# A change to a kernel

A Trainium2 kernel in Tile. Each change is traced through the code before it is run; then its result is given, and at the end why.

## The inputs

From the reference program:

~~~python
kernel_name = 'mk_prb_d1_jaxref_r4_d96c4e'
~~~

The reference program's inputs, by name, type and shape:

~~~text
L0_attn_x: float32 [8, 512, 256]
L0_attn_Wg: float32 [256, 256]
L0_attn_bg: float32 [256]
L0_attn_Wv: float32 [256, 256]
L0_attn_bv: float32 [256]
L0_attn_Wd: float32 [256, 256]
L0_attn_bd: float32 [256]
L0_ffn_Wg: float32 [8, 256]
L0_ffn_bg: float32 [8]
L0_ffn_bias: float32 [8]
L0_ffn_W1: float32 [8, 1024, 256]
L0_ffn_b1: float32 [8, 1024]
L0_ffn_W2: float32 [8, 256, 1024]
L0_ffn_b2: float32 [8, 256]
L0_ffn_Ws1: float32 [1024, 256]
L0_ffn_bs1: float32 [1024]
L0_ffn_Ws2: float32 [256, 1024]
L0_ffn_bs2: float32 [256]
~~~

## The kernel

This version passes the check below.

~~~python
from contextlib import ExitStack
import concourse.bass as bass
import concourse.tile as tile
from concourse import mybir
from concourse.masks import make_identity, make_upper_triangular
from concourse._compat import with_exitstack
F32 = mybir.dt.float32
FR = mybir.dt.float32r
I32 = mybir.dt.int32
AF = mybir.ActivationFunctionType
ALU = mybir.AluOpType
AX = mybir.AxisListType
PSUM = bass.MemoryType.PSUM
DRAM = bass.MemoryType.DRAM
P = 128
D = 256
KD = D // P
B = 8
S = 512
T = B * S
NT = T // P
TB = S // P
E = 8
H = 1024
MH = H // P
ST = 256
SH = ST // P
SHIFT = 8
NJ = 2 * T // ST + E - 1
NS = NJ * ST
NSH = T // ST
WF = 4 * H
EPS = 1e-5
N_BEFORE = 7
class InOrder:
    def __init__(self, tc, engine):
        self.tc, self.engine = tc, engine
    def __getattr__(self, name):
        op = getattr(self.engine, name)
        def call(*args, **kwargs):
            return self.tc.keep_in_program_order(op(*args, **kwargs))
        return call
@with_exitstack
def scan_moe_kernel(ctx, tc, x, wa, ba, wg, gb, wcat, b2, out):
    nc = tc.nc
    pe, dve, act, pool, sp = (
        InOrder(tc, e) for e in (nc.tensor, nc.vector, nc.scalar, nc.gpsimd, nc.sync)
    )
    cst = ctx.enter_context(tc.tile_pool(name="cst", bufs=1))
    s8 = ctx.enter_context(tc.tile_pool(name="s8", bufs=4))
    s4 = ctx.enter_context(tc.tile_pool(name="s4", bufs=13))
    s2 = ctx.enter_context(tc.tile_pool(name="s2", bufs=8))
    s1 = ctx.enter_context(tc.tile_pool(name="s1", bufs=3))
    small = ctx.enter_context(tc.tile_pool(name="small", bufs=4))
    ps_t = ctx.enter_context(tc.tile_pool(name="ps_t", bufs=2, space=PSUM))
    ps_h = ctx.enter_context(tc.tile_pool(name="ps_h", bufs=4, space=PSUM))
    ps_y = ctx.enter_context(tc.tile_pool(name="ps_y", bufs=2, space=PSUM))
    dr = ctx.enter_context(tc.tile_pool(name="dr", bufs=1, space=DRAM))
    def t8(name, tag):
        return s8.tile([P, 2, 1024], FR, tag=tag, name=name)
    def t4(name, dt=F32):
        return s4.tile([P, 1024], dt, tag="s4", name=name)
    def t2(name, dt=F32):
        return s2.tile([P, 512], dt, tag="s2", name=name)
    def tp(name):
        return ps_t.tile([P, 512], F32, tag="tp", name=name)
    def hp(name):
        return ps_h.tile([P, 512], F32, tag="hp", name=name)
    def yp(name):
        return ps_y.tile([P, 512], F32, tag="yp", name=name)
    xnd = dr.tile([T, D], F32, name="xnd")
    tab = dr.tile([P, NS // P], I32, name="tab")
    yg = dr.tile([NS, D], F32, name="yg")
    xts = [dr.tile([P, 2, KD, ST], F32, name=f"xts{t}") for t in range(NSH)]
    def split(hl, raw, n=1024):
        act.copy(hl[:, 0, :n], raw[:, :n])
        dve.tensor_tensor(hl[:, 1, :n], raw[:, :n], hl[:, 0, :n].bitcast(F32), ALU.subtract)
    xacc = cst.tile([P, NT, D], F32, name="xacc")
    xv = x.rearrange("(i p) d -> p i d", p=P)
    def load_x(b):
        sp.dma_start(xacc[:, b * TB : (b + 1) * TB, :], xv[:, b * TB : (b + 1) * TB, :])
    def load_w(name, src, raws):
        for c in range(4):
            raw = t4(f"raw{name}_{c}")
            sp.dma_start(raw, src(c * 1024, (c + 1) * 1024))
            raws[c] = raw
        b1 = small.tile([P, MH], F32, tag="b1", name=f"b1{name}")
        sp.dma_start(b1, src(WF, WF + MH))
        return b1
    def shared_src(a, b):
        return wcat[E, :, a:b]
    load_x(0)
    wgp = cst.tile([P, KD, P], F32, name="wgp")
    pool.memset(wgp, 0.0)
    act.dma_start(wgp[:, :, :E], wg.rearrange("p (k e) -> p k e", k=KD))
    gbr = cst.tile([P, 2, E], F32, name="gbr")
    act.dma_start(gbr, gb.partition_broadcast(P))
    bat = cst.tile([P, 4 * KD], F32, name="bat")
    act.dma_start(bat, ba)
    wa_raw = [t4("wa_raw0"), t4("wa_raw1")]
    for n in range(2):
        sp.dma_start(wa_raw[n][:, :768], wa[:, n * 768 : (n + 1) * 768])
    for b in range(1, B):
        load_x(b)
    epst = cst.tile([P, 1], F32, name="epst")
    pool.memset(epst, EPS)
    ident = cst.tile([P, P], F32, name="ident")
    make_identity(nc, ident)
    tri = cst.tile([P, P], F32, name="tri")
    make_upper_triangular(nc, tri, 1.0, diag=False)
    ones = cst.tile([P, P], F32, name="ones")
    pool.memset(ones, 1.0)
    iot_i = cst.tile([1, NJ], I32, name="iot_i")
    pool.iota(iot_i, pattern=[[1, NJ]], base=0, channel_multiplier=0)
    iot = cst.tile([1, NJ], F32, name="iot")
    pool.tensor_copy(iot, iot_i)
    tok = cst.tile([P, NT], I32, name="tok")
    pool.iota(tok, pattern=[[P, NT]], base=0, channel_multiplier=1)
    tab_s = cst.tile([P, NS // P], I32, name="tab_s")
    pool.memset(tab_s, 0)
    pool.dma_start(tab, tab_s)
    wgx = cst.tile([P, KD, P], FR, name="wgx")
    gbs = cst.tile([P, E], F32, name="gbs")
    mv = cst.tile([P, NT, 2], F32, name="mv")
    sd = cst.tile([P, NT], F32, name="sd")
    rs = cst.tile([P, NT], F32, name="rs")
    xn, xt = {}, {}
    sps = yp("sps").rearrange("p (i w) -> p i w", w=2 * E)
    def stats(b):
        st = small.tile([P, TB, 6], F32, tag="st", name=f"st{b}")
        for i in range(TB):
            dve.bn_stats(st[:, i], xacc[:, b * TB + i, :])
        for i in range(TB):
            dve.bn_aggr(mv[:, b * TB + i], st[:, i])
    def scale(b0, b1):
        i0, i1 = b0 * TB, b1 * TB
        act.activation(sd[:, i0:i1], mv[:, i0:i1, 1], AF.Sqrt, bias=epst)
        dve.reciprocal(rs[:, i0:i1], sd[:, i0:i1])
    def norm(b):
        xb = t4(f"xn{b}")
        for i in range(TB):
            ti = b * TB + i
            dve.tensor_scalar(
                xb[:, i * D : (i + 1) * D], xacc[:, ti, :],
                mv[:, ti, 0:1], rs[:, ti : ti + 1], ALU.subtract, ALU.mult,
            )
        sp.dma_start(
            xnd[b * S : (b + 1) * S, :].rearrange("(i p) d -> p i d", p=P),
            xb.rearrange("p (i d) -> p i d", d=D),
        )
        xn[b] = xb
    def trans(b):
        xb = xn.pop(b)
        xt[b] = t8(f"xt{b}", "hh").rearrange("p h (k t) -> p h k t", k=KD)
        for k in range(KD):
            pt = tp(f"pt{b}_{k}")
            for i in range(TB):
                pe.transpose(
                    pt[:, i * P : (i + 1) * P], xb[:, i * D + k * P : i * D + (k + 1) * P], ident
                )
            act.copy(xt[b][:, 0, k], pt)
            dve.tensor_tensor(xt[b][:, 1, k], pt, xt[b][:, 0, k].bitcast(F32), ALU.subtract)
        for h in range(S // ST):
            sp.dma_start(
                xts[b * (S // ST) + h], xt[b][:, :, :, h * ST : (h + 1) * ST].bitcast(F32)
            )
    lg = {}
    def logits(b):
        lt = hp(f"lt{b}")
        n = 0
        for k in range(KD):
            for a in range(2):
                pe.matmul(lt, wgx[:, k], xt[b][:, a, k], start=n == 0, stop=n == 2 * KD - 1)
                n += 1
        lg[b] = t2(f"lg{b}")
        act.copy(lg[b][: 2 * E], lt[: 2 * E])
    def logits_out(b):
        l = lg.pop(b)
        for i in range(TB):
            pe.transpose(
                sps[:, b * TB + i, :], l[: 2 * E, i * P : (i + 1) * P], ident[: 2 * E, : 2 * E]
            )
    wts = [cst.tile([P, NT], F32, name=f"wt{k}") for k in range(2)]
    posi = [cst.tile([P, NT], I32, name=f"posi{k}") for k in range(2)]
    eidx = cst.tile([1, NJ], I32, name="eidx")
    def ie(v):
        return v.rearrange("p e i -> p i e")
    def over_e(v):
        return v[:, None, :].to_broadcast([P, E, NT])
    def over_i(v):
        return v[:, :, None].to_broadcast([P, E, NT])
    def route_choice():
        ra, rb, rc = t4("ra"), t4("rb"), t4("rc")
        def r(tl, n):
            return tl[:, n * 256 : (n + 1) * 256].rearrange("p (e i) -> p e i", e=E)
        sc, eq, m1h, m2h = (r(ra, n) for n in range(4))
        cc, s2v, mm, cs = (r(rb, n) for n in range(4))
        krank, segm = r(rc, 0), r(rc, 1)
        for e in range(E):
            pool.memset(krank[:, e, :], float(E - e))
        pool.memset(segm, 1.0)
        pool.memset(segm[:, :, 0:1], 0.0)
        dve.tensor_tensor(
            eq, sps[:, :, E:].rearrange("p i e -> p e i"), over_i(gbs), ALU.add
        )
        dve.tensor_tensor(sc, sps[:, :, :E].rearrange("p i e -> p e i"), eq, ALU.add)
        act.activation(sc, sc, AF.Sigmoid)
        for k, (src, hot) in enumerate(((sc, m1h), (s2v, m2h))):
            cm = small.tile([P, NT], F32, tag="cm", name=f"cm{k}")
            dve.tensor_reduce(wts[k], ie(src), AX.X, ALU.max)
            dve.tensor_tensor(eq, src, over_e(wts[k]), ALU.is_equal)
            dve.tensor_tensor(cc, eq, krank, ALU.mult)
            dve.tensor_reduce(cm, ie(cc), AX.X, ALU.max)
            dve.tensor_tensor(hot, cc, over_e(cm), ALU.is_equal)
            if k == 0:
                dve.scalar_tensor_tensor(s2v, hot, -2.0, sc, ALU.mult, ALU.add)
        dve.tensor_tensor(mm, m1h, m2h, ALU.add)
        rsum = small.tile([P, E], F32, tag="rsum", name="rsum", bufs=1)
        dve.tensor_reduce(rsum, mm, AX.X, ALU.add)
        dve.tensor_tensor_scan(
            cs.rearrange("p e i -> p (e i)"), segm.rearrange("p e i -> p (e i)"),
            mm.rearrange("p e i -> p (e i)"), 0.0, ALU.mult, ALU.add,
        )
        return rc, rsum, cs, m1h, m2h, eq, cc
    def route_slots(rc, rsum, cs, m1h, m2h, pf, pr):
        pps = yp("pps")
        pe.matmul(pps[:, :E], ones, rsum, start=True, stop=True)
        pe.matmul(pps[:, E : 2 * E], tri, rsum, start=True, stop=True)
        def sm(name, dt=F32):
            return small.tile([P, E], dt, tag=name, name=name, bufs=1)
        ni, ntl, cum, base = sm("ni", I32), sm("ntl"), sm("cum"), sm("base")
        dve.tensor_scalar(ni, pps[:, :E], float(ST - 1), None, ALU.add)
        dve.tensor_single_scalar(ni, ni, SHIFT, ALU.logical_shift_right)
        dve.tensor_copy(ntl, ni)
        dve.tensor_tensor_scan(cum, ones[:, :E], ntl, 0.0, ALU.mult, ALU.add)
        dve.tensor_tensor(base, cum, ntl, ALU.subtract)
        dve.tensor_scalar(base, base, float(ST), -1.0, ALU.mult, ALU.add)
        dve.tensor_tensor(base, base, pps[:, E : 2 * E], ALU.add)
        dve.tensor_tensor(pf, cs, over_i(base), ALU.add)
        post = [small.tile([P, NT], I32, tag=f"post{k}", name=f"post{k}", bufs=1) for k in range(2)]
        for k, hot in enumerate((m1h, m2h)):
            psf = small.tile([P, NT], F32, tag="cm", name=f"psf{k}")
            row = small.tile([P, NT], I32, tag="cmi", name=f"row{k}", bufs=2)
            dve.tensor_tensor(pr, pf, hot, ALU.mult)
            dve.tensor_reduce(psf, ie(pr), AX.X, ALU.add)
            dve.tensor_copy(posi[k], psf)
            dve.tensor_single_scalar(row, posi[k], P - 1, ALU.bitwise_and)
            dve.tensor_single_scalar(post[k], posi[k], 7, ALU.logical_shift_right)
            dve.scalar_tensor_tensor(post[k], row, float(NS // P), post[k], ALU.mult, ALU.add)
        ec = rc[0:1, 512 : 512 + NJ * E].rearrange("p (j e) -> p j e", e=E)
        dve.tensor_tensor(
            ec, iot[:, :, None].to_broadcast([1, NJ, E]),
            cum[0:1, None, :].to_broadcast([1, NJ, E]), ALU.is_ge,
        )
        ef = small.tile([1, NJ], F32, tag="ef", name="ef", bufs=1)
        dve.tensor_reduce(ef, ec, AX.X, ALU.add)
        dve.tensor_scalar(eidx, ef, float(E - 1), None, ALU.min)
        flat = tab.rearrange("p (c o) -> (p c) o", o=1)
        for ti in range(NT):
            for k in range(2):
                ins = pool.indirect_dma_start(
                    out=flat, out_offset=bass.IndirectOffsetOnAxis(ap=post[k][:, ti : ti + 1], axis=0),
                    in_=tok[:, ti : ti + 1], in_offset=None,
                    bounds_check=NS - 1,
                ).ins
                tc.declare_no_dep(ins, group="scatter", reason="slots are distinct")
                tc.add_to_no_dep_group("scatter", ins)
        pool.dma_start(tab_s, tab)
    war = []
    def wa_hl(w, a, k, et):
        o = (w * KD + k) * D + et * P
        return war[o // 768][:, a, o % 768 : o % 768 + P]
    acts, hs = {}, {}
    def scan_mm(b, et):
        got = []
        for w, fn in enumerate((AF.Sigmoid, AF.Tanh, AF.Sigmoid)):
            ph = hp(f"pa{b}_{et}_{w}")
            n = 0
            for k in range(KD):
                for a, wl in ((0, 0), (1, 0), (0, 1)):
                    pe.matmul(
                        ph, wa_hl(w, wl, k, et), xt[b][:, a, k], start=n == 0, stop=n == 3 * KD - 1
                    )
                    n += 1
            sa = t2(f"sa{b}_{et}_{w}")
            act.activation(sa, ph, fn, bias=bat[:, w * KD + et : w * KD + et + 1])
            got.append(sa)
        acts[b, et] = got
    def scan_run(b, et):
        g, v, d = acts.pop((b, et))
        dve.tensor_scalar(d, d, 0.998, 0.001, ALU.mult, ALU.add)
        dve.tensor_tensor(g, g, v, ALU.mult)
        dve.tensor_tensor_scan(v, d, g, 0.0, ALU.mult, ALU.add)
        hs[b, et] = v
    def scan_bias(b, et):
        v = hs[b, et]
        act.activation(v, v, AF.Identity, bias=bat[:, 3 * KD + et : 3 * KD + et + 1])
    def scan_out(b):
        for et in range(KD):
            v = hs.pop((b, et))
            pt = tp(f"ph{b}_{et}")
            for i in range(TB):
                pe.transpose(pt[:, i * P : (i + 1) * P], v[:, i * P : (i + 1) * P], ident)
            xs = xacc[:, b * TB : (b + 1) * TB, et * P : (et + 1) * P]
            dve.tensor_tensor(xs, pt.rearrange("p (i e) -> p i e", e=P), xs, ALU.add)
    def layer1(name, half, w, b1, xt):
        hf = t4(f"hf{name}_{half}")
        wv = w[half].rearrange("p h (c k f) -> p h c k f", c=2, k=KD)
        for c in range(2):
            ph = hp(f"ph{name}_{half}_{c}")
            for q in range(2):
                n = 0
                for k in range(KD):
                    for a, wl in ((0, 0), (1, 0), (0, 1)):
                        pe.matmul(
                            ph[:, q * ST : (q + 1) * ST],
                            wv[:, wl, c, k, q * P : (q + 1) * P],
                            xt[:, a, k],
                            start=n == 0, stop=n == 3 * KD - 1,
                        )
                        n += 1
            for q in range(2):
                m = half * 4 + c * 2 + q
                act.activation(
                    hf[:, (c * 2 + q) * ST : (c * 2 + q + 1) * ST],
                    ph[:, q * ST : (q + 1) * ST], AF.Gelu, bias=b1[:, m : m + 1],
                )
        return hf
    def split_h(name, half, hf):
        hh = t8(f"hh{name}_{half}", "hh")
        if half == 0:
            act.copy(hh[:, 0], hf)
        else:
            dve.tensor_copy(hh[:, 0], hf)
        dve.tensor_tensor(hh[:, 1], hf, hh[:, 0].bitcast(F32), ALU.subtract)
        return hh
    def layer2(name, w, hl):
        py = yp(f"py{name}")
        for s in range(SH):
            n = 0
            for m in range(MH):
                wv = w[2 + m // 4].rearrange("p h (m d) -> p h m d", m=4)[:, :, m % 4]
                hv = hl[m // 4].rearrange("p h (m t) -> p h m t", m=4)[:, :, m % 4]
                for a, wl in ((0, 0), (0, 1), (1, 0)):
                    pe.matmul(
                        py[:, s * D : (s + 1) * D],
                        hv[:, a, s * P : (s + 1) * P], wv[:, wl],
                        start=n == 0, stop=n == 3 * MH - 1,
                    )
                    n += 1
        return py
    parts = [0] * NSH
    def part_done(t):
        parts[t] += 1
        if parts[t] == 2:
            sp.dma_start(
                out[t * ST : (t + 1) * ST, :].rearrange("(s p) d -> p s d", p=P),
                xacc[:, t * SH : (t + 1) * SH, :],
            )
    def gather(t):
        yt = t4(f"yt{t}").rearrange("p (s k d) -> p s k d", s=SH, k=2)
        for s in range(SH):
            ti = t * SH + s
            for k in range(2):
                pool.indirect_dma_start(
                    out=yt[:, s, k, :], out_offset=None, in_=yg,
                    in_offset=bass.IndirectOffsetOnAxis(ap=posi[k][:, ti : ti + 1], axis=0),
                    bounds_check=NS - 1,
                )
        return t, yt
    def combine(t, yt):
        for s in range(SH):
            ti = t * SH + s
            for k in range(2):
                dve.scalar_tensor_tensor(
                    xacc[:, ti], yt[:, s, k], wts[k][:, ti : ti + 1], xacc[:, ti], ALU.mult, ALU.add
                )
        part_done(t)
    class Shared:
        def __init__(self, t, first):
            self.t, self.name, self.head = t, f"s{t}", first or self
            self.w, self.raws = {}, {}
        def load(self):
            if self.head is self:
                self.b1 = load_w(self.name, shared_src, self.raws)
        def load_bias(self):
            pass
        def load_rows(self):
            rows = t4(f"xs{self.t}", FR)
            sp.dma_start(rows.bitcast(F32), xts[self.t].rearrange("p h k t -> p (h k t)"))
            self.xt = rows.rearrange("p (h k t) -> p h k t", h=2, k=KD)
        def split(self, c):
            if self.head is self:
                self.w[c] = t8(f"w{self.name}_{c}", "w1" if c < 2 else "w2")
                split(self.w[c], self.raws.pop(c))
        def prepare(self):
            pass
        def first(self, half):
            if half == 0:
                self.hf, self.hl = [], []
            self.hf.append(layer1(self.name, half, self.head.w, self.head.b1, self.xt))
        def split_h(self, half):
            self.hl.append(split_h(self.name, half, self.hf[half]))
        def second(self):
            py = layer2(self.name, self.head.w, self.hl)
            xs = xacc[:, self.t * SH : (self.t + 1) * SH, :]
            dve.tensor_tensor(xs, py.rearrange("p (s d) -> p s d", s=SH), xs, ALU.add)
            part_done(self.t)
    class Routed(Shared):
        def __init__(self, j):
            self.t, self.name, self.head = j, f"e{j}", self
            self.w, self.raws = {}, {}
        def load(self):
            ev = nc.sync.value_load(eidx[0:1, self.t : self.t + 1], min_val=0, max_val=E - 1)
            self.b1 = load_w(
                self.name,
                lambda a, b: wcat[bass.ds(ev, 1), :, a:b].rearrange("o p f -> p (o f)"),
                self.raws,
            )
            self.ev = ev
        def load_bias(self):
            self.bb = s1.tile([P, D], F32, tag="bb", name=f"bb{self.t}")
            sp.dma_start(
                self.bb, b2[bass.ds(self.ev, 1), :].rearrange("o d -> (o d)").partition_broadcast(P)
            )
        def load_rows(self):
            self.rows = s2.tile([P, SH, D], F32, tag="s2", name=f"xr{self.t}")
            for s in range(SH):
                c = self.t * SH + s
                pool.indirect_dma_start(
                    out=self.rows[:, s, :], out_offset=None, in_=xnd,
                    in_offset=bass.IndirectOffsetOnAxis(ap=tab_s[:, c : c + 1], axis=0),
                    bounds_check=T - 1,
                )
        def prepare(self):
            pt = tp(f"px{self.t}").rearrange("p (k t) -> p k t", k=KD)
            for k in range(KD):
                for s in range(SH):
                    pe.transpose(
                        pt[:, k, s * P : (s + 1) * P], self.rows[:, s, k * P : (k + 1) * P], ident
                    )
            self.xt = t4(f"xe{self.t}", FR).rearrange("p (h k t) -> p h k t", h=2, k=KD)
            act.copy(self.xt[:, 0], pt)
            dve.tensor_tensor(self.xt[:, 1], pt, self.xt[:, 0].bitcast(F32), ALU.subtract)
        def second(self):
            py = layer2(self.name, self.w, self.hl)
            ys = s2.tile([P, SH, D], F32, tag="s2", name=f"ys{self.t}")
            dve.tensor_tensor(
                ys, py.rearrange("p (s d) -> p s d", s=SH),
                self.bb[:, None, :].to_broadcast([P, SH, D]), ALU.add,
            )
            pool.dma_start(
                yg[self.t * ST : (self.t + 1) * ST, :].rearrange("(s p) d -> p s d", p=P), ys
            )
    jobs = []
    for t in range(N_BEFORE):
        jobs.append(Shared(t, jobs[0] if t else None))
    jobs += [Routed(j) for j in range(NJ)]
    again = N_BEFORE + NJ
    for t in range(N_BEFORE, NSH):
        jobs.append(Shared(t, jobs[again] if t > N_BEFORE else None))
    act.activation(sd[:, :1], epst, AF.Sqrt, bias=epst)
    act.copy(wgx, wgp)
    pool.tensor_tensor(wgx[:, :, E : 2 * E], wgp[:, :, :E], wgx[:, :, :E].bitcast(F32), ALU.subtract)
    stats(0)
    scale(0, 1)
    for n in range(2):
        war.append(t8(f"war{n}", "w1"))
        act.copy(war[n][:, 0, :768], wa_raw[n][:, :768])
        pool.tensor_tensor(
            war[n][:, 1, :768], wa_raw[n][:, :768], war[n][:, 0, :768].bitcast(F32), ALU.subtract
        )
    norm(0)
    trans(0)
    logits(0)
    stats(1)
    scale(1, 2)
    norm(1)
    jobs[0].load()
    turn = [(1,), (2,), (3,), (4,), (5, 6), (7,), (), (), ()]
    stat = [(2, 3), (4,), (5,), (6, 7), (), (), (), ()]
    for b in range(B):
        new = turn[b]
        scan_mm(b, 0)
        if b < 6:
            for n in turn[b - 1] if b else (0,):
                logits_out(n)
        if b > 0:
            scan_bias(b - 1, 1)
        for n in new[:1]:
            trans(n)
        for n in new[1:]:
            norm(n)
        if b == 6:
            chosen = route_choice()
        if b == 7:
            route_slots(*chosen)
        scan_run(b, 0)
        scan_mm(b, 1)
        scan_bias(b, 0)
        for n in new[1:]:
            trans(n)
        for n in new:
            logits(n)
        for n in stat[b]:
            stats(n)
        if b in (0, 2, 3):
            scale(*{0: (2, 4), 2: (4, 6), 3: (6, 8)}[b])
        for n in turn[b + 1][:1]:
            norm(n)
        scan_run(b, 1)
        if b > 0:
            scan_out(b - 1)
        if b == 5:
            logits_out(7)
        if b == 2:
            dve.tensor_tensor(gbs, gbr[:, 0], gbr[:, 1], ALU.add)
        if b in (3, 5, 6, 7):
            jobs[0].split({3: 0, 5: 1, 6: 2, 7: 3}[b])
        if b == 4:
            jobs[0].load_rows()
            jobs[1].load_rows()
    scan_bias(B - 1, 1)
    todo, got = list(range(NSH)), []
    for n, job in enumerate(jobs):
        nxt = jobs[n + 1] if n + 1 < len(jobs) else None
        if n + 2 < len(jobs):
            jobs[n + 2].load()
            jobs[n + 2].load_rows()
        if nxt:
            nxt.load_bias()
            nxt.split(0)
        job.first(0)
        job.split_h(0)
        if nxt:
            nxt.split(1)
        job.first(1)
        if nxt:
            nxt.prepare()
        job.split_h(1)
        if n == 0:
            scan_out(B - 1)
        else:
            jobs[n - 1].second()
        if nxt:
            nxt.split(2)
            nxt.split(3)
        if n >= again:
            for t, yt in got:
                combine(t, yt)
            got = [gather(t) for t in todo[:2]]
            del todo[:2]
    jobs[-1].second()
def kernel(**inputs):
    import numpy as np
    import concourse.bacc as bacc
    from concourse.bass_utils import run_bass_kernel_spmd as run
    a = {k: np.asarray(v) for k, v in inputs.items()}
    def kt(w):
        return w.reshape(KD, P, -1).transpose(1, 0, 2)
    arrays = {}
    arrays["x"] = a["L0_attn_x"].reshape(T, D)
    arrays["wa"] = np.concatenate(
        [kt(a[f"L0_attn_{n}"]).reshape(P, -1) for n in ("Wg", "Wv", "Wd")], axis=1
    )
    arrays["ba"] = np.concatenate(
        [a[f"L0_attn_{n}"].reshape(KD, P).T for n in ("bg", "bv", "bd")]
        + [a["L0_ffn_bs2"].reshape(KD, P).T],
        axis=1,
    )
    arrays["wg"] = kt(a["L0_ffn_Wg"].T).reshape(P, -1)
    arrays["gb"] = np.stack([a["L0_ffn_bg"], a["L0_ffn_bias"]])
    w1 = np.concatenate([a["L0_ffn_W1"], a["L0_ffn_Ws1"][None]])
    w2 = np.concatenate([a["L0_ffn_W2"], a["L0_ffn_Ws2"][None]])
    b1 = np.concatenate([a["L0_ffn_b1"], a["L0_ffn_bs1"][None]])
    w1 = w1.reshape(E + 1, 4, H // 4, KD, P).transpose(0, 4, 1, 3, 2).reshape(E + 1, P, -1)
    w2 = w2.reshape(E + 1, D, MH, P).transpose(0, 3, 2, 1).reshape(E + 1, P, -1)
    b1 = b1.reshape(E + 1, MH, P).transpose(0, 2, 1)
    arrays["wcat"] = np.concatenate([w1, w2, b1], axis=2)
    arrays["b2"] = a["L0_ffn_b2"]
    arrays = {f"in_{k}": np.ascontiguousarray(v) for k, v in arrays.items()}
    nc = bacc.Bacc("TRN2", target_bir_lowering=False, num_devices=1)
    args = [
        nc.dram_tensor(k, v.shape, mybir.dt.from_np(v.dtype), kind="ExternalInput").ap()
        for k, v in arrays.items()
    ]
    o = nc.dram_tensor("out_0", (T, D), F32, kind="ExternalOutput").ap()
    with tile.TileContext(nc, schedule_with_timeline_sim=True) as tc:
        scan_moe_kernel(tc, *args, o)
    r = run(nc, [arrays], core_ids=[0])
    return r.results[0]["out_0"].reshape(B, S, D)
~~~

## The check

Each version is built for the chip and then run in the instruction-level simulator with its race detector on. The run must end, and the outputs must be finite and agree with the reference within bounds. A version can fail by a data race, a semaphore race, a deadlock, NaN or inf, wrong values, a read of memory that it has not written, or a refusal by the build. The simulator fills memory that was never written with NaN and refuses most reads of bytes that still belong to an earlier tile. Tile gives a tile its slot at its first write; tiles of one tag take their slots in the order in which the code first writes them, while other ready work may be reordered; a deadlock over slots is found when the kernel is built.

## Change 1, to the kernel above

~~~diff
--- before.py
+++ after.py
@@ -31,7 +31,8 @@
 NSH = T // ST
 WF = 4 * H
 EPS = 1e-5
-N_BEFORE = 7
+TAKE = 4
+N_BEFORE = 12
 class InOrder:
     def __init__(self, tc, engine):
         self.tc, self.engine = tc, engine
@@ -70,7 +71,7 @@
         return ps_y.tile([P, 512], F32, tag="yp", name=name)
     xnd = dr.tile([T, D], F32, name="xnd")
     tab = dr.tile([P, NS // P], I32, name="tab")
-    yg = dr.tile([NS, D], F32, name="yg")
+    yk = dr.tile([2 * T + P, D], F32, name="yk")
     xts = [dr.tile([P, 2, KD, ST], F32, name=f"xts{t}") for t in range(NSH)]
     def split(hl, raw, n=1024):
         act.copy(hl[:, 0, :n], raw[:, :n])
@@ -114,11 +115,12 @@
     pool.iota(iot_i, pattern=[[1, NJ]], base=0, channel_multiplier=0)
     iot = cst.tile([1, NJ], F32, name="iot")
     pool.tensor_copy(iot, iot_i)
-    tok = cst.tile([P, NT], I32, name="tok")
-    pool.iota(tok, pattern=[[P, NT]], base=0, channel_multiplier=1)
+    dest = cst.tile([P, 2 * NT], I32, name="dest")
+    pool.iota(dest, pattern=[[P, 2 * NT]], base=0, channel_multiplier=1)
     tab_s = cst.tile([P, NS // P], I32, name="tab_s")
-    pool.memset(tab_s, 0)
+    pool.iota(tab_s, pattern=[[0, NS // P]], base=2 * T, channel_multiplier=1)
     pool.dma_start(tab, tab_s)
+    tok = cst.tile([P, NS // P], I32, name="tok")
     wgx = cst.tile([P, KD, P], FR, name="wgx")
     gbs = cst.tile([P, E], F32, name="gbs")
     mv = cst.tile([P, NT, 2], F32, name="mv")
@@ -181,7 +183,6 @@
                 sps[:, b * TB + i, :], l[: 2 * E, i * P : (i + 1) * P], ident[: 2 * E, : 2 * E]
             )
     wts = [cst.tile([P, NT], F32, name=f"wt{k}") for k in range(2)]
-    posi = [cst.tile([P, NT], I32, name=f"posi{k}") for k in range(2)]
     eidx = cst.tile([1, NJ], I32, name="eidx")
     def ie(v):
         return v.rearrange("p e i -> p i e")
@@ -240,12 +241,13 @@
         post = [small.tile([P, NT], I32, tag=f"post{k}", name=f"post{k}", bufs=1) for k in range(2)]
         for k, hot in enumerate((m1h, m2h)):
             psf = small.tile([P, NT], F32, tag="cm", name=f"psf{k}")
-            row = small.tile([P, NT], I32, tag="cmi", name=f"row{k}", bufs=2)
+            slot = small.tile([P, NT], I32, tag="slot", name=f"slot{k}", bufs=2)
+            row = small.tile([P, NT], I32, tag="row", name=f"row{k}", bufs=2)
             dve.tensor_tensor(pr, pf, hot, ALU.mult)
             dve.tensor_reduce(psf, ie(pr), AX.X, ALU.add)
-            dve.tensor_copy(posi[k], psf)
-            dve.tensor_single_scalar(row, posi[k], P - 1, ALU.bitwise_and)
-            dve.tensor_single_scalar(post[k], posi[k], 7, ALU.logical_shift_right)
+            dve.tensor_copy(slot, psf)
+            dve.tensor_single_scalar(row, slot, P - 1, ALU.bitwise_and)
+            dve.tensor_single_scalar(post[k], slot, 7, ALU.logical_shift_right)
             dve.scalar_tensor_tensor(post[k], row, float(NS // P), post[k], ALU.mult, ALU.add)
         ec = rc[0:1, 512 : 512 + NJ * E].rearrange("p (j e) -> p j e", e=E)
         dve.tensor_tensor(
@@ -260,12 +262,13 @@
             for k in range(2):
                 ins = pool.indirect_dma_start(
                     out=flat, out_offset=bass.IndirectOffsetOnAxis(ap=post[k][:, ti : ti + 1], axis=0),
-                    in_=tok[:, ti : ti + 1], in_offset=None,
+                    in_=dest[:, k * NT + ti : k * NT + ti + 1], in_offset=None,
                     bounds_check=NS - 1,
                 ).ins
                 tc.declare_no_dep(ins, group="scatter", reason="slots are distinct")
                 tc.add_to_no_dep_group("scatter", ins)
         pool.dma_start(tab_s, tab)
+        dve.tensor_single_scalar(tok, tab_s, T - 1, ALU.bitwise_and)
     war = []
     def wa_hl(w, a, k, et):
         o = (w * KD + k) * D + et * P
@@ -357,23 +360,18 @@
                 out[t * ST : (t + 1) * ST, :].rearrange("(s p) d -> p s d", p=P),
                 xacc[:, t * SH : (t + 1) * SH, :],
             )
-    def gather(t):
-        yt = t4(f"yt{t}").rearrange("p (s k d) -> p s k d", s=SH, k=2)
-        for s in range(SH):
-            ti = t * SH + s
-            for k in range(2):
-                pool.indirect_dma_start(
-                    out=yt[:, s, k, :], out_offset=None, in_=yg,
-                    in_offset=bass.IndirectOffsetOnAxis(ap=posi[k][:, ti : ti + 1], axis=0),
-                    bounds_check=NS - 1,
-                )
+    def fetch(t):
+        yt = t4(f"yt{t}").rearrange("p (k s d) -> p k s d", s=SH, k=2)
+        for k in range(2):
+            r0 = k * T + t * ST
+            sp.dma_start(yt[:, k], yk[r0 : r0 + ST, :].rearrange("(s p) d -> p s d", p=P))
         return t, yt
     def combine(t, yt):
         for s in range(SH):
             ti = t * SH + s
             for k in range(2):
                 dve.scalar_tensor_tensor(
-                    xacc[:, ti], yt[:, s, k], wts[k][:, ti : ti + 1], xacc[:, ti], ALU.mult, ALU.add
+                    xacc[:, ti], yt[:, k, s], wts[k][:, ti : ti + 1], xacc[:, ti], ALU.mult, ALU.add
                 )
         part_done(t)
     class Shared:
@@ -429,7 +427,7 @@
                 c = self.t * SH + s
                 pool.indirect_dma_start(
                     out=self.rows[:, s, :], out_offset=None, in_=xnd,
-                    in_offset=bass.IndirectOffsetOnAxis(ap=tab_s[:, c : c + 1], axis=0),
+                    in_offset=bass.IndirectOffsetOnAxis(ap=tok[:, c : c + 1], axis=0),
                     bounds_check=T - 1,
                 )
         def prepare(self):
@@ -449,9 +447,14 @@
                 ys, py.rearrange("p (s d) -> p s d", s=SH),
                 self.bb[:, None, :].to_broadcast([P, SH, D]), ALU.add,
             )
-            pool.dma_start(
-                yg[self.t * ST : (self.t + 1) * ST, :].rearrange("(s p) d -> p s d", p=P), ys
-            )
+            for s in range(SH):
+                c = self.t * SH + s
+                ins = pool.indirect_dma_start(
+                    out=yk, out_offset=bass.IndirectOffsetOnAxis(ap=tab_s[:, c : c + 1], axis=0),
+                    in_=ys[:, s, :], in_offset=None, bounds_check=2 * T + P - 1,
+                ).ins
+                tc.declare_no_dep(ins, group="results", reason="each row has one slot; no one reads the last P")
+                tc.add_to_no_dep_group("results", ins)
     jobs = []
     for t in range(N_BEFORE):
         jobs.append(Shared(t, jobs[0] if t else None))
@@ -477,46 +480,33 @@
     scale(1, 2)
     norm(1)
     jobs[0].load()
-    turn = [(1,), (2,), (3,), (4,), (5, 6), (7,), (), (), ()]
     stat = [(2, 3), (4,), (5,), (6, 7), (), (), (), ()]
     for b in range(B):
-        new = turn[b]
+        n = b + 1
         scan_mm(b, 0)
-        if b < 6:
-            for n in turn[b - 1] if b else (0,):
-                logits_out(n)
+        logits_out(b)
         if b > 0:
             scan_bias(b - 1, 1)
-        for n in new[:1]:
+        if n < B:
             trans(n)
-        for n in new[1:]:
-            norm(n)
-        if b == 6:
-            chosen = route_choice()
-        if b == 7:
-            route_slots(*chosen)
         scan_run(b, 0)
         scan_mm(b, 1)
         scan_bias(b, 0)
-        for n in new[1:]:
-            trans(n)
-        for n in new:
+        if n < B:
             logits(n)
-        for n in stat[b]:
-            stats(n)
+        for m in stat[b]:
+            stats(m)
         if b in (0, 2, 3):
             scale(*{0: (2, 4), 2: (4, 6), 3: (6, 8)}[b])
-        for n in turn[b + 1][:1]:
-            norm(n)
+        if n + 1 < B:
+            norm(n + 1)
         scan_run(b, 1)
         if b > 0:
             scan_out(b - 1)
-        if b == 5:
-            logits_out(7)
         if b == 2:
             dve.tensor_tensor(gbs, gbr[:, 0], gbr[:, 1], ALU.add)
-        if b in (3, 5, 6, 7):
-            jobs[0].split({3: 0, 5: 1, 6: 2, 7: 3}[b])
+        if 3 <= b < B - 1:
+            jobs[0].split(b - 3)
         if b == 4:
             jobs[0].load_rows()
             jobs[1].load_rows()
@@ -540,16 +530,21 @@
         job.split_h(1)
         if n == 0:
             scan_out(B - 1)
+            chosen = route_choice()
         else:
             jobs[n - 1].second()
+        if n == 1:
+            route_slots(*chosen)
         if nxt:
             nxt.split(2)
             nxt.split(3)
         if n >= again:
             for t, yt in got:
                 combine(t, yt)
-            got = [gather(t) for t in todo[:2]]
-            del todo[:2]
+            got = [fetch(t) for t in todo[:TAKE]]
+            del todo[:TAKE]
+    for t, yt in got:
+        combine(t, yt)
     jobs[-1].second()
 def kernel(**inputs):
     import numpy as np
~~~

### Trace

1. Hunks in order.
- `TAKE = 4`, `N_BEFORE = 12`: job list; `again` = 12 + 39 = 51 (NJ = 32 + 7 = 39), 55 jobs, four shared jobs after the routed ones.
- `yg` becomes `yk`, [2T + P, D] = [8320, 256] in DRAM.
- `dest` iota [128, 64]; `tab_s` filled by iota; new `tok` [128, 78].
- `posi` removed; `slot`, `row` in `small`, bufs=2.
- The scatter writes `dest` columns into `tab`; `tok = tab_s & (T - 1)`.
- `gather` becomes `fetch`, plain SP DMAs from `yk`; `combine` reads `yt[:, k, s]`.
- `load_rows` indexes by `tok`.
- `Routed.second` scatters `ys` into `yk`, no-dep group "results".
- Scan loop simplified; `jobs[0].split(b - 3)` for `3 <= b < B - 1`; routing removed there. Tags touched: w1, w2, hh, s4, s2, tp, hp, yp.
- Job loop: `route_choice` at n == 0, `route_slots` at n == 1, a last `combine`.

2. Splits of job 0. Are all four chunks made? b = 3, 4, 5, 6 give `split(0)` to `split(3)`. All four exist.

3. Tag w1, four slots (`s8` bufs=4). First writes: `war0`, `war1`, `ws0_0` (b=3), `ws0_1` (b=4): four live. The next w1 tile is job 12's `split(0)` at n = 11, after the `war` tiles are last read in `scan_mm(7, 1)`. A slot is free. At n = 11: `ws0_0`, `ws0_1`, `we0_0`, `we0_1`, four. Tag w2 holds `ws0_2`, `ws0_3` until job 11's `second` at n = 12; `we0_2`, `we0_3` at n = 11 make four; `we1_2` at n = 12 follows that `second`. It fits.

4. Tag hh in the scan loop. `xt[b]` is read by `logits(b)`, its DMA, and `scan_mm(b, 0/1)`. `trans(b+1)` in trip b makes two live. Closed against four slots.

5. Scan order. `norm(n + 1)` in trip b is batch b + 2. b=0: `stats(2,3)`, `scale(2,4)`, `norm(2)`. b=1: `stats(4)`, `norm(3)`. b=2: `stats(5)`, `scale(4,6)`, `norm(4)`. b=3: `stats(6,7)`, `scale(6,8)`, `norm(5)`. b=4: `norm(6)`; b=5: `norm(7)`. Each `rs` column is written before its use. `norm(b+2)` reads `xacc` before `scan_out(b+2)` changes it, three trips later. `trans(7)` and `logits(7)` run at b=6, `logits_out(7)` at b=7. `lg.pop(b)` finds `lg[b]` from trip b-1. `load_rows` at b=4 reads `xts[0]`, `xts[1]`, written by `trans(0)`.

6. Tag s2, eight slots. Trip b: `lg[b]` live, `scan_mm(b,0)` adds three, and `hs[b-1,0]`, `hs[b-1,1]` are held: 6. `logits_out(b)` frees one; `scan_run(b,0)` frees g and d: 3 left. `scan_mm(b,1)` brings 6, `logits(n)` 7. Under eight.

7. Tag yp, two banks. `sps` takes one at `logits_out(0)` and holds it until the two reads at the top of `route_choice`. Order of first writes: `sps`; at n = 0 no `second`; `route_choice` reads `sps`; at n = 1 `pys0`, then `pps`. `pps` takes the bank of `sps`, whose reads stand earlier on DVE. `pys1` at n = 2 needs the bank of `pys0`, released by its add. No cycle. The two matmuls into `pps` are single groups with `start=True`; per the Trainium skill (PSUM — Partial Sum Buffer) the second clears bits only, so columns 0..7 keep their data.

8. Tag s4, 13 slots, at n = 0 and 1. Job 0's raws are all split. Live at n=0: `xs0`, `xs1`, `xs2`, `hf` twice, then `ra`, `rb`, `rc`: 8. At n=1 `xs3` and two more `hf` at most: 11. `ra` to `rc` are released after `route_slots`. First writes of `ra`, `rb`: `eq` in `ra`, `cc` in `rb`, `krank` in `rc` on Pool; all before reads. Job 12's load comes at n = 10, long after `eidx` and `tok` are written at n = 1.

9. Tables. `dest[p, j]` = 128j + p, so column k·32 + ti holds k·4096 + 128ti + p = k·T + token; largest 8191. `tab_s` default is 8192 + p, at most 8319 = 2T + P − 1, inside `bounds_check`. `tok` = value & 4095: 8192 + p gives p, a written row of `xnd`; k·T + token gives token. `post` = (slot & 127)·78 + (slot >> 7), so slot s sits at `tab[s % 128, s // 128]`; job j column 2j + s, partition p matches `rows[p, s]` and `ys[p, s]`. `slot0/1` and `row0/1` each have two buffers. `tok` follows `pool.dma_start(tab_s, tab)`, a tracked read after write; the AND is int32 SBUF to SBUF on DVE, the form used for `row`.

10. Results scatter. Within one DMA the 128 indices are distinct: real slots name distinct rows, padded slots name 8192 + p with distinct p. That meets the uniqueness rule of the Trainium skill (DMA: Bandwidth & Descriptors). Across DMAs: are two writes of the same bytes left unordered? Real rows: no, since each (k, token) has one slot. Padded rows: NS = 9984 slots, 8192 real, so 1792 padded slots share 128 rows, at least 14 writes per row on average. At most 32 + 8 − 1 jobs can be full or partial, and any trailing job that is wholly padding writes rows 8192..8319 with s = 0 and again with s = 1. A partial last job of an expert with under 128 tokens does the same for the upper partitions. The lines `tc.declare_no_dep(ins, group="results", ...)` and `add_to_no_dep_group` remove the order between these DMAs. The same page states that two DMAs on one queue are not ordered in their writes and only a completion wait orders them. The two DMAs of one job issue back to back with no wait between. This is a write-write overlap in DRAM. The reason string concedes it. The rows are never read, so values are unharmed. In the old "scatter" group the addresses were truly disjoint; here they are not. How the race detector treats a declared group is not in the printed lines.

11. Tail. n = 51: `jobs[50].second()` issues the last scatter, then `fetch(0..3)`. n = 52: combine 0–3, fetch 4–7; n = 53: 8–11; n = 54: 12–15; the last loop combines 12–15. All sixteen are combined; `jobs[-1].second()` completes tile 15's two parts. `fetch` is outside the group, so it waits on the writers of `yk`. It reads rows under 8192, all written.

12. s4 in the tail. n = 51: `xs12`, `xs13`, `xs14`, two `hf`, job 51's raws (the last split at n = 50), four `yt`: 9. n = 52: `xs15` added, `xs12` released, four old `yt` combined before four new fetches. At most about 13 before releases, and each release stands earlier in program order. No cycle.

13. Weighing. Slots, indices and values hold. The one unclosed access is the repeated write to rows 8192..8319 of `yk` by DMAs whose order was declared away; the overlap occurs for any routing, since 1792 slots map to 128 rows. It is first met at the first expert's padded tail. If the detector honours the declaration, the version passes with right values. The forecast from the printed lines is a data race in DRAM.

Verdict before the run: it fails with a data race (chance of passing: 47 in 100).

### Result

The version failed with a data race.

~~~text
RaceCondition: Single-core race (core 0)
WRITE(yk_86) without proper synchronization with prior op WRITE(yk_86) that updates DMASW3_49 to 192, but this WRITE only waited on DMASW3_49 >= 176. Both are SDMA packets (numbered per (queue, engine) ring, over the whole run, in the order their producers registered them): prior is packet #91 on SWDGE queue 0 (qPoolDynamic) engine 0; current is packet #92 on SWDGE queue 0 (qPoolDynamic) engine 0: same ring (engine 0), but no packet from #91 up to (not including) #92 carries DMB or WB, and a bit on the later packet itself orders nothing before it. Remedy: DMB or WB on the earlier packet (or on [cut]
Prior Instruction I-3885 :  PL DMACopy wait:S[DVE_49]>=330 out=[dt.float32@yk_86_set:[[256, 8320], [1, 256]]] in=[dt.float32@ys4_3881_set:[[512, 128], [1, 256]], dt.int32@tab_s_143_set+8:[[78, 128], [1, 1]], R[Pool_val_8319_3883]] queue=qPoolDynamic mode=Copy oob_is_err=True cce_op=AluOpType.bypass single_packet=False ant_dge_precooked=False  update:S[DMASW3_49]+=16
Current Instruction I-3888 :  PL DMACopy wait:S[DMASW4_49]>=176 out=[dt.float32@yk_86_set:[[256, 8320], [1, 256]]] in=[dt.float32@ys4_3881_set+256:[[512, 128], [1, 256]], dt.int32@tab_s_143_set+9:[[78, 128], [1, 1]], R[Pool_val_8319_3886]] queue=qPoolDynamic mode=Copy oob_is_err=True cce_op=AluOpType.bypass single_packet=False ant_dge_precooked=False  update:S[DMASW4_49]+=16
~~~

## Trying a fix

Step 10 found this fault. I-3885 and I-3888 are job 4's two scatters, reading `tab_s` columns 8 and 9; a padded slot on one partition p in both names row 8192 + p of `yk_86`. Each slot needs its own spare row, which makes the "results" declaration true.

~~~diff
--- before.py
+++ after.py
@@ -72,5 +72,5 @@
     xnd = dr.tile([T, D], F32, name="xnd")
     tab = dr.tile([P, NS // P], I32, name="tab")
-    yk = dr.tile([2 * T + P, D], F32, name="yk")
+    yk = dr.tile([2 * T + NS, D], F32, name="yk")
     xts = [dr.tile([P, 2, KD, ST], F32, name=f"xts{t}") for t in range(NSH)]
     def split(hl, raw, n=1024):
@@ -119,5 +119,5 @@
     pool.iota(dest, pattern=[[P, 2 * NT]], base=0, channel_multiplier=1)
     tab_s = cst.tile([P, NS // P], I32, name="tab_s")
-    pool.iota(tab_s, pattern=[[0, NS // P]], base=2 * T, channel_multiplier=1)
+    pool.iota(tab_s, pattern=[[P, NS // P]], base=2 * T, channel_multiplier=1)
     pool.dma_start(tab, tab_s)
     tok = cst.tile([P, NS // P], I32, name="tok")
@@ -452,7 +452,7 @@
                 ins = pool.indirect_dma_start(
                     out=yk, out_offset=bass.IndirectOffsetOnAxis(ap=tab_s[:, c : c + 1], axis=0),
-                    in_=ys[:, s, :], in_offset=None, bounds_check=2 * T + P - 1,
+                    in_=ys[:, s, :], in_offset=None, bounds_check=2 * T + NS - 1,
                 ).ins
-                tc.declare_no_dep(ins, group="results", reason="each row has one slot; no one reads the last P")
+                tc.declare_no_dep(ins, group="results", reason="each row has one slot; no one reads the last NS")
                 tc.add_to_no_dep_group("results", ins)
     jobs = []
~~~

The default becomes 8192 + 128c + p, distinct for all 9984 slots, at most 18175 and inside the new bound. Masking with 4095 still gives a written row of `xnd`, and `fetch` reads only below 8192. The cost is `yk` at 18176 rows of 1 KiB in DRAM, about 18.6 MB. The build passed with this order of tiles; a fault in the tail could still be hidden, but steps 11 and 12 hold. Chance of passing: 90 in 100.

The patched version passed the check.

The run confirms that the race is gone with the "results" group kept, and that the larger table of results and the new default rows give right values in the simulator; the patched version was not run on a chip. The patch cures the fault for the check and adds no order. It gives up DRAM: `yk` grows from 8320 to 18176 rows. No other place needs mending; the "scatter" group has distinct slots.

## Why change 1 failed

The rule, from the message and the Trainium skill (DMA: Bandwidth & Descriptors) alike: two DMAs on one ring are not ordered in their writes. The failing run, with the repair that keeps the group and passes, shows that `declare_no_dep` does not excuse overlapping bytes. In the original kernel the group "scatter" had truly distinct slots, and results went to disjoint ranges of `yg`.

By the code, `fetch` does not read the contested rows, so on a chip they would not reach the output (not run); the checker objects.

On a chip. Only the checker objects to this; by the code and the pages no harm to the result on a chip follows (not run).

The trace in hindsight. Step 10 decided it. The result settles the doubt left in steps 10 and 13: the detector does not honour the declaration for overlapping bytes. The reported pair is of the kind that step 10 described, the two DMAs of one job issued back to back. Step 11's "it waits on the writers of `yk`" rested on builder behaviour that is not printed, and step 12's "about 13" was an estimate; the patched version keeps those lines and ran to the end in the simulator.

To carry over. When indirect scatters are put in a no-dependency group, compute the destination of padded or default indices too: two DMAs of the group must not write the same row unless something else orders them, and the checker holds to this even for rows that are never read.
